# Reordering the per-slot software pipeline plan of the row-wise ViT tower, with the token-finishing stage moved to the end of the preceding slot

A Trainium2 kernel in raw Bass, reviewed for correctness before it was run.

## The reference

~~~python
import numpy as np
import jax
import jax.numpy as jnp
def _softmax(x, axis=-1):
    return jax.nn.softmax(x, axis=axis)
def _gelu(x):
    return jax.nn.gelu(x, approximate=True)
def _silu(x):
    return jax.nn.silu(x)
def _sigmoid(x):
    return jax.nn.sigmoid(x)
def _layernorm(x, axis=-1, eps=1e-05):
    m = jnp.mean(x, axis=axis, keepdims=True)
    v = jnp.var(x, axis=axis, keepdims=True)
    return (x - m) / jnp.sqrt(v + eps)
def _scatter_add(tgt, idx, src, axis=0):
    return tgt.at[idx].add(src)
def _segment_sum(src, seg, n):
    return jax.ops.segment_sum(src, seg, n)
kernel_name = 'mk_vit_tower_d2_tok_img512_r4_03a5ab'
def setup_inputs(seed: int=0):
    np.random.seed(seed)
    _w = jnp.asarray
    def _rec_inputs():
        import jax
        import jax.numpy as jnp
        _rk = jax.random.key(seed)
        x = -0.000356955 + 1 * jax.random.normal(jax.random.fold_in(_rk, 1), (64, 3, 224, 224), jnp.float32)
        return x
    x = _rec_inputs()
    def _L0_tok_setup():
        import jax, jax.numpy as jnp
        import numpy as np
        P = 16
        SHIFT = P // 2
        EPS = 1e-05
        def _shift2d(img, dy, dx):
            H, W = (img.shape[2], img.shape[3])
            pad = ((0, 0), (0, 0), (max(dy, 0), max(-dy, 0)), (max(dx, 0), max(-dx, 0)))
            z = jnp.pad(img, pad)
            return z[:, :, max(-dy, 0):max(-dy, 0) + H, max(-dx, 0):max(-dx, 0) + W]
        def _patchify(img):
            B, C, H, W = img.shape
            nH, nW = (H // P, W // P)
            t = img.reshape(B, C, nH, P, nW, P).transpose(0, 2, 4, 1, 3, 5)
            return t.reshape(B, nH * nW, C * P * P)
        key = jax.random.key(seed)
        ks = jax.random.split(key, 8)
        B, C, H, Wd = (128, 3, 224, 224)
        embed_dim = 128
        d_main = embed_dim // 2
        d_shift = embed_dim // 8
        fan_in = C * P * P
        std = 0.02
        x = jax.random.normal(ks[0], (B, C, H, Wd), dtype=jnp.float32)
        W_main = jax.random.normal(ks[1], (d_main, fan_in), dtype=jnp.float32) * std
        b_main = jnp.zeros((d_main,), dtype=jnp.float32)
        W_sx = jax.random.normal(ks[2], (d_shift, fan_in), dtype=jnp.float32) * std
        b_sx = jnp.zeros((d_shift,), dtype=jnp.float32)
        W_sy = jax.random.normal(ks[3], (d_shift, fan_in), dtype=jnp.float32) * std
        b_sy = jnp.zeros((d_shift,), dtype=jnp.float32)
        ln_g = jnp.ones((embed_dim,), dtype=jnp.float32)
        ln_b = jnp.zeros((embed_dim,), dtype=jnp.float32)
        return {'x': x, 'W_main': W_main, 'b_main': b_main, 'W_sx': W_sx, 'b_sx': b_sx, 'W_sy': W_sy, 'b_sy': b_sy, 'ln_g': ln_g, 'ln_b': ln_b}
    _L0_tok_all = _L0_tok_setup()
    _L0_tok_in = {k: v for k, v in _L0_tok_all.items() if k in ('W_main', 'b_main', 'W_sx', 'b_sx', 'W_sy', 'b_sy', 'ln_g', 'ln_b')}
    del _L0_tok_all
    def _L0_attn_setup():
        import math
        import jax, jax.numpy as jnp
        import numpy as np
        INPUT_DIM = 128
        HIDDEN_DIM = 128
        BATCH = 8
        SEQ_LEN = 1024
        def _xavier(key, shape):
            fan_out, fan_in = shape
            limit = math.sqrt(6.0 / (fan_in + fan_out))
            return jax.random.uniform(key, shape, jnp.float32, -limit, limit)
        key = jax.random.key(seed)
        kx, kA, kB, kC, kD, kWg = jax.random.split(key, 6)
        return {'x': jax.random.normal(kx, (BATCH, SEQ_LEN, INPUT_DIM), jnp.float32), 'A': jax.random.uniform(kA, (HIDDEN_DIM,), jnp.float32, 0.8, 0.95), 'B': _xavier(kB, (HIDDEN_DIM, INPUT_DIM)), 'C': _xavier(kC, (HIDDEN_DIM, HIDDEN_DIM)), 'D': _xavier(kD, (HIDDEN_DIM, INPUT_DIM)), 'Wg': _xavier(kWg, (HIDDEN_DIM, INPUT_DIM)), 'bias_h': jnp.zeros((HIDDEN_DIM,), jnp.float32), 'bias_y': jnp.zeros((HIDDEN_DIM,), jnp.float32)}
    _L0_attn_all = _L0_attn_setup()
    _L0_attn_in = {k: v for k, v in _L0_attn_all.items() if k in ('A', 'B', 'C', 'D', 'Wg', 'bias_h', 'bias_y')}
    del _L0_attn_all
    def _L0_ffn_setup():
        import jax, jax.numpy as jnp
        import numpy as np
        MARK_AX = 0
        OP_MUL = 1
        OPCODE_BASE = 2
        ALU_LO, ALU_HI = (64, 80)
        AX_CARRY_LO, AX_CARRY_HI = (96, 112)
        OUTPUT_LO, OUTPUT_HI = (128, 144)
        NIB_A, NIB_B, RESULT, OP_START = (0, 1, 2, 3)
        GE_DIM = 160
        N_POS = 8
        N_LAYERS = 7
        OPCODE = 27
        def _decode_nibble(x16):
            return jnp.argmax(x16 > 0.5, axis=-1).astype(x16.dtype)
        key = jax.random.key(seed)
        k1, k2, k3 = jax.random.split(key, 3)
        x_bd = jax.random.uniform(k1, (4, 2048, 128), dtype=jnp.float32)
        W = jax.random.normal(k2, (N_LAYERS, GE_DIM, GE_DIM), dtype=jnp.float32) * 0.05
        b = jax.random.normal(k3, (N_LAYERS, GE_DIM), dtype=jnp.float32) * 0.01
        return {'x_bd': x_bd, 'W': W, 'b': b}
    _L0_ffn_all = _L0_ffn_setup()
    _L0_ffn_in = {k: v for k, v in _L0_ffn_all.items() if k in ('W', 'b')}
    del _L0_ffn_all
    def _L1_attn_setup():
        import jax, jax.numpy as jnp
        import numpy as np
        B, T, I, H, O = (32, 128, 128, 256, 128)
        key = jax.random.key(seed)
        ks = jax.random.split(key, 7)
        s_ih = 1.0 / np.sqrt(H)
        s_lin = 1.0 / np.sqrt(H)
        return {'x': jax.random.normal(ks[0], (B, T, I), dtype=jnp.float32), 'W_ih': jax.random.uniform(ks[1], (H, I), jnp.float32, -s_ih, s_ih), 'W_hh': jax.random.uniform(ks[2], (H, H), jnp.float32, -s_ih, s_ih), 'b_ih': jax.random.uniform(ks[3], (H,), jnp.float32, -s_ih, s_ih), 'b_hh': jax.random.uniform(ks[4], (H,), jnp.float32, -s_ih, s_ih), 'W_out': jax.random.uniform(ks[5], (O, H), jnp.float32, -s_lin, s_lin), 'b_out': jax.random.uniform(ks[6], (O,), jnp.float32, -s_lin, s_lin)}
    _L1_attn_all = _L1_attn_setup()
    _L1_attn_in = {k: v for k, v in _L1_attn_all.items() if k in ('W_ih', 'W_hh', 'b_ih', 'b_hh', 'W_out', 'b_out')}
    del _L1_attn_all
    def _L1_ffn_setup():
        import jax, jax.numpy as jnp
        import numpy as np
        B, N, D, E = (8, 2048, 128, 8)
        H = 2 * D
        key = jax.random.key(seed)
        ks = jax.random.split(key, 7)
        s = 0.02
        return {'x': jax.random.normal(ks[0], (B, N, D), dtype=jnp.float32), 'W1': jax.random.normal(ks[1], (E, D, H), dtype=jnp.float32) * s, 'b1': jnp.zeros((E, H), dtype=jnp.float32), 'W2': jax.random.normal(ks[2], (E, H, D), dtype=jnp.float32) * s, 'b2': jnp.zeros((E, D), dtype=jnp.float32), 'Wg': jax.random.normal(ks[3], (D, E), dtype=jnp.float32) * s, 'bg': jnp.zeros((E,), dtype=jnp.float32)}
    _L1_ffn_all = _L1_ffn_setup()
    _L1_ffn_in = {k: v for k, v in _L1_ffn_all.items() if k in ('W1', 'b1', 'W2', 'b2', 'Wg', 'bg')}
    del _L1_ffn_all
    return {'x': x, 'L0_tok_W_main': _L0_tok_in['W_main'], 'L0_tok_b_main': _L0_tok_in['b_main'], 'L0_tok_W_sx': _L0_tok_in['W_sx'], 'L0_tok_b_sx': _L0_tok_in['b_sx'], 'L0_tok_W_sy': _L0_tok_in['W_sy'], 'L0_tok_b_sy': _L0_tok_in['b_sy'], 'L0_tok_ln_g': _L0_tok_in['ln_g'], 'L0_tok_ln_b': _L0_tok_in['ln_b'], 'L0_attn_A': _L0_attn_in['A'], 'L0_attn_B': _L0_attn_in['B'], 'L0_attn_C': _L0_attn_in['C'], 'L0_attn_D': _L0_attn_in['D'], 'L0_attn_Wg': _L0_attn_in['Wg'], 'L0_attn_bias_h': _L0_attn_in['bias_h'], 'L0_attn_bias_y': _L0_attn_in['bias_y'], 'L0_ffn_W': _L0_ffn_in['W'], 'L0_ffn_b': _L0_ffn_in['b'], 'L1_attn_W_ih': _L1_attn_in['W_ih'], 'L1_attn_W_hh': _L1_attn_in['W_hh'], 'L1_attn_b_ih': _L1_attn_in['b_ih'], 'L1_attn_b_hh': _L1_attn_in['b_hh'], 'L1_attn_W_out': _L1_attn_in['W_out'], 'L1_attn_b_out': _L1_attn_in['b_out'], 'L1_ffn_W1': _L1_ffn_in['W1'], 'L1_ffn_b1': _L1_ffn_in['b1'], 'L1_ffn_W2': _L1_ffn_in['W2'], 'L1_ffn_b2': _L1_ffn_in['b2'], 'L1_ffn_Wg': _L1_ffn_in['Wg'], 'L1_ffn_bg': _L1_ffn_in['bg']}
def reference(x, L0_tok_W_main, L0_tok_b_main, L0_tok_W_sx, L0_tok_b_sx, L0_tok_W_sy, L0_tok_b_sy, L0_tok_ln_g, L0_tok_ln_b, L0_attn_A, L0_attn_B, L0_attn_C, L0_attn_D, L0_attn_Wg, L0_attn_bias_h, L0_attn_bias_y, L0_ffn_W, L0_ffn_b, L1_attn_W_ih, L1_attn_W_hh, L1_attn_b_ih, L1_attn_b_hh, L1_attn_W_out, L1_attn_b_out, L1_ffn_W1, L1_ffn_b1, L1_ffn_W2, L1_ffn_b2, L1_ffn_Wg, L1_ffn_bg):
    import jax
    import jax.numpy as jnp
    def _L0_tok_ref(x, W_main, b_main, W_sx, b_sx, W_sy, b_sy, ln_g, ln_b):
        import jax, jax.numpy as jnp
        import numpy as np
        P = 16
        SHIFT = P // 2
        EPS = 1e-05
        def _shift2d(img, dy, dx):
            H, W = (img.shape[2], img.shape[3])
            pad = ((0, 0), (0, 0), (max(dy, 0), max(-dy, 0)), (max(dx, 0), max(-dx, 0)))
            z = jnp.pad(img, pad)
            return z[:, :, max(-dy, 0):max(-dy, 0) + H, max(-dx, 0):max(-dx, 0) + W]
        def _patchify(img):
            B, C, H, W = img.shape
            nH, nW = (H // P, W // P)
            t = img.reshape(B, C, nH, P, nW, P).transpose(0, 2, 4, 1, 3, 5)
            return t.reshape(B, nH * nW, C * P * P)
        def proj(img, W, b):
            return jnp.einsum('bnf,of->bno', _patchify(img), W) + b
        main = proj(x, W_main, b_main)
        xl = proj(_shift2d(x, 0, -SHIFT), W_sx, b_sx)
        xr = proj(_shift2d(x, 0, SHIFT), W_sx, b_sx)
        yu = proj(_shift2d(x, -SHIFT, 0), W_sy, b_sy)
        yd = proj(_shift2d(x, SHIFT, 0), W_sy, b_sy)
        tok = jnp.concatenate([main, xl, xr, yu, yd], axis=-1)
        mu = jnp.mean(tok, axis=-1, keepdims=True)
        var = jnp.mean(jnp.square(tok - mu), axis=-1, keepdims=True)
        return (tok - mu) * jax.lax.rsqrt(var + EPS) * ln_g + ln_b
    def _L0_attn_ref(x, A, B, C, D, Wg, bias_h, bias_y):
        import math
        import jax, jax.numpy as jnp
        import numpy as np
        INPUT_DIM = 128
        HIDDEN_DIM = 128
        BATCH = 8
        SEQ_LEN = 1024
        def _xavier(key, shape):
            fan_out, fan_in = shape
            limit = math.sqrt(6.0 / (fan_in + fan_out))
            return jax.random.uniform(key, shape, jnp.float32, -limit, limit)
        hidden_dim = A.shape[0]
        g = jnp.clip(jax.nn.sigmoid(jnp.einsum('bti,hi->bth', x, Wg)), 0.05, 0.95)
        xB = jnp.einsum('bti,hi->bth', x, B)
        a_coef = 1.0 - g * (1.0 - A)
        b_coef = g * (xB + bias_h)
        def step(h, ab):
            a_t, b_t = ab
            h = a_t * h + b_t
            return (h, h)
        h0 = jnp.zeros((x.shape[0], hidden_dim), x.dtype)
        _, hs = jax.lax.scan(step, h0, (jnp.swapaxes(a_coef, 0, 1), jnp.swapaxes(b_coef, 0, 1)))
        hs = jnp.swapaxes(hs, 0, 1)
        scale = 1.0 / math.sqrt(hidden_dim)
        y = (jnp.einsum('bth,oh->bto', hs, C) + jnp.einsum('bti,hi->bth', x, D) + bias_y) * scale
        return y
    def _L0_ffn_ref(x_bd, W, b):
        import jax, jax.numpy as jnp
        import numpy as np
        MARK_AX = 0
        OP_MUL = 1
        OPCODE_BASE = 2
        ALU_LO, ALU_HI = (64, 80)
        AX_CARRY_LO, AX_CARRY_HI = (96, 112)
        OUTPUT_LO, OUTPUT_HI = (128, 144)
        NIB_A, NIB_B, RESULT, OP_START = (0, 1, 2, 3)
        GE_DIM = 160
        N_POS = 8
        N_LAYERS = 7
        OPCODE = 27
        def _decode_nibble(x16):
            return jnp.argmax(x16 > 0.5, axis=-1).astype(x16.dtype)
        B, S, D = x_bd.shape
        mask = (x_bd[..., MARK_AX] >= 0.5) & (x_bd[..., OP_MUL] >= 0.5)
        a_lo = _decode_nibble(x_bd[..., ALU_LO:ALU_LO + 16])
        a_hi = _decode_nibble(x_bd[..., ALU_HI:ALU_HI + 16])
        b_lo = _decode_nibble(x_bd[..., AX_CARRY_LO:AX_CARRY_LO + 16])
        b_hi = _decode_nibble(x_bd[..., AX_CARRY_HI:AX_CARRY_HI + 16])
        op_val = x_bd[..., OPCODE_BASE + OPCODE]
        x_ge = jnp.zeros((B, S, N_POS, GE_DIM), dtype=x_bd.dtype)
        x_ge = x_ge.at[..., 0, NIB_A].set(a_lo)
        x_ge = x_ge.at[..., 1, NIB_A].set(a_hi)
        x_ge = x_ge.at[..., 0, NIB_B].set(b_lo)
        x_ge = x_ge.at[..., 1, NIB_B].set(b_hi)
        x_ge = x_ge.at[..., :, OP_START + OPCODE].set(op_val[..., None])
        h = x_ge
        for i in range(N_LAYERS):
            h = jnp.einsum('bspd,ed->bspe', h, W[i]) + b[i]
            if i < N_LAYERS - 1:
                h = jax.nn.relu(h)
        res_lo = jnp.clip(jnp.round(h[..., 0, RESULT]), 0, 15).astype(jnp.int32)
        res_hi = jnp.clip(jnp.round(h[..., 1, RESULT]), 0, 15).astype(jnp.int32)
        m = mask[..., None].astype(x_bd.dtype)
        add_lo = 2.0 * jax.nn.one_hot(res_lo, 16, dtype=x_bd.dtype) * m
        add_hi = 2.0 * jax.nn.one_hot(res_hi, 16, dtype=x_bd.dtype) * m
        out = x_bd.at[..., OUTPUT_LO:OUTPUT_LO + 16].add(add_lo)
        out = out.at[..., OUTPUT_HI:OUTPUT_HI + 16].add(add_hi)
        return out
    def _L1_attn_ref(x, W_ih, W_hh, b_ih, b_hh, W_out, b_out):
        import jax, jax.numpy as jnp
        import numpy as np
        B, T, I, H, O = (32, 128, 128, 256, 128)
        xp = jnp.einsum('bti,hi->bth', x, W_ih) + b_ih + b_hh
        h0 = jnp.zeros((x.shape[0], W_hh.shape[0]), dtype=x.dtype)
        def step(h, xp_t):
            h = jax.nn.relu(xp_t + h @ W_hh.T)
            return (h, h)
        _, hs = jax.lax.scan(step, h0, jnp.swapaxes(xp, 0, 1))
        hs = jnp.swapaxes(hs, 0, 1)
        return jnp.einsum('bth,oh->bto', hs, W_out) + b_out
    def _L1_ffn_ref(x, W1, b1, W2, b2, Wg, bg):
        import jax, jax.numpy as jnp
        import numpy as np
        B, N, D, E = (8, 2048, 128, 8)
        H = 2 * D
        Bs, Ns, Ds = x.shape
        xf = x.reshape(Bs * Ns, Ds)
        logits = xf @ Wg + bg
        idx = jnp.argmax(logits, axis=-1)
        out = jnp.zeros_like(xf)
        num_experts = W1.shape[0]
        for e in range(num_experts):
            h = jax.nn.relu(xf @ W1[e] + b1[e])
            y = h @ W2[e] + b2[e]
            out = jnp.where((idx == e)[:, None], y, out)
        return out.reshape(Bs, Ns, Ds)
    h = _L0_tok_ref(x, L0_tok_W_main, L0_tok_b_main, L0_tok_W_sx, L0_tok_b_sx, L0_tok_W_sy, L0_tok_b_sy, L0_tok_ln_g, L0_tok_ln_b)
    h = h + _L0_attn_ref(_layernorm(h, axis=-1), L0_attn_A, L0_attn_B, L0_attn_C, L0_attn_D, L0_attn_Wg, L0_attn_bias_h, L0_attn_bias_y)
    h = h + _L0_ffn_ref(_layernorm(h, axis=-1), L0_ffn_W, L0_ffn_b)
    h = h + _L1_attn_ref(_layernorm(h, axis=-1), L1_attn_W_ih, L1_attn_W_hh, L1_attn_b_ih, L1_attn_b_hh, L1_attn_W_out, L1_attn_b_out)
    h = h + _L1_ffn_ref(_layernorm(h, axis=-1), L1_ffn_W1, L1_ffn_b1, L1_ffn_W2, L1_ffn_b2, L1_ffn_Wg, L1_ffn_bg)
    return h
_drawn_inputs = setup_inputs
def setup_inputs(seed=0):
    import zlib
    import numpy as np
    out = dict(_drawn_inputs(seed))
    spreads = {'L0_tok_b_main': (0.0, 0.1),
     'L0_tok_b_sx': (0.0, 0.1),
     'L0_tok_b_sy': (0.0, 0.1),
     'L0_tok_ln_g': (1.0, 0.2),
     'L0_tok_ln_b': (0.0, 0.1),
     'L0_attn_bias_h': (0.0, 0.1),
     'L0_attn_bias_y': (0.0, 0.752),
     'L1_ffn_b1': (0.0, 0.75),
     'L1_ffn_b2': (0.0, 0.1),
     'L1_ffn_bg': (0.0, 0.1)}
    factors = {'L1_attn_b_ih': 6.742, 'L1_attn_b_hh': 6.475, 'L1_attn_b_out': 2.823, 'L1_ffn_W1': 2.704}
    for name, (base, spread) in spreads.items():
        noise = np.random.default_rng([zlib.crc32(name.encode()), seed]).standard_normal(out[name].shape)
        drawn = base * np.exp(spread * noise) if base else spread * noise
        out[name] = jnp.asarray(drawn.astype(out[name].dtype))
    for name, factor in factors.items():
        out[name] = (out[name] * factor).astype(out[name].dtype)
    return out
~~~

## The kernel before

This version passed the check below.

Parts that the change does not touch are left out, as marked.

~~~python
from contextlib import ExitStack
import concourse.bass as bass
import numpy as np
from concourse import mybir
F32 = mybir.dt.float32
BF16 = mybir.dt.bfloat16
U32 = mybir.dt.uint32
I32 = mybir.dt.int32
ALU = mybir.AluOpType
ACT = mybir.ActivationFunctionType
AX = mybir.AxisListType
P = 128
B, SIDE, PATCH = 64, 14, 16
ROW = B * SIDE
HALF = ROW // 2
TILES = ROW // P
KC = 3 * PATCH * PATCH // P
PADDED = B * (SIDE + 1)
GROUP = 4
NE = 8
TOKENS = SIDE * ROW
TS = 256
MT = TS // P
CAP = TOKENS + TS
NTILES = (TOKENS + NE * (TS - 1)) // TS
WIDE = 2 * P + 4
WEXP = 4 * P + 4
NBUF = 8
NFIN = 4
NOWHERE = 60000.0
EPS = 1e-5
HSCALE = float(P) ** -0.5
SPANS = ((0, 4), (4, TILES))
V_TOKB, V_A, V_BH, V_BY, V_BO, NVEC = range(6)
LOOP = (2, 8)
LINKS = 21
POOL_LINKS = 10
PLAN = [
    ["finish_tok", "e", "xp1", "o0"],
    ["gates0", "o1"],
    ["open0", "gates1", "h4"],
    ["open1", "h4_add", "project0a", "project0b"],
    ["scan", "d", "project0c"],
    ["h4_stats", "y0", "y1", "h3n"],
    ["tok_stats", "h2", "keep0", "z5n", "project1a"],
    ["h2_add", "keep1", "xp2", "n1"],
    ["h2_stats", "xp3", "z5", "project1b"],
    ["logits"],
    ["h1_stats", "z3n", "project1c"],
    ["pick", "z1n"],
    ["keep2", "prefix", "z3"],
    ["keep3", "xp0", "place"],
]
JOBS = {"e": (("e", 0), ("e", 1), 1), "gates0": (("sigmoid", 0), ("inputs", 0), 1),
        "gates1": (("sigmoid", 1), ("inputs", 1), 1), "o0": (("o", 0), -1), "o1": (("o", 1), -1),
        "h4": (("h4", 0), ("h4", 1), -1), "y0": (("y", 0), 1), "y1": (("y", 1), 1),
        "h2": (("h2", 0), ("h2", 1), 1), "d": (("d", 0), ("d", 1), 2),
        "z5": (("z5", 0), ("z5", 1), -1), "logits": (("logits", 0), -1),
        "z3": (("z3", 0), ("z3", 1), 1), "prefix": (("prefix", 0), -1)}
PER_ROW = {"e": 2, "sigmoid": 2, "inputs": 2, "o": 2, "h4": 2, "y": 2, "h2": 2, "d": 2, "z5": 2,
           "logits": 1, "z3": 2, "prefix": 1, "project0": 1, "project1": 1}
GENERAL = 4
class Row:
    def __init__(self, base, off):
        self.base, self.off, self.par = base, off, off % 2
    def valid(self):
        return not isinstance(self.base, int) or 0 <= self.base + self.off < SIDE
    def shift(self, by):
        return Row(self.base, self.off + by)
    def first(self):
        return isinstance(self.base, int) and self.base + self.off == 0
    def early(self):
        return isinstance(self.base, int) and self.base + self.off < 2
    def index(self):
        return self.base + self.off
    def count(self, per_row, n):
        return self.base * per_row + (self.off * per_row + n)
    def pair_count(self, per_row):
        if isinstance(self.base, int):
            return per_row * ((self.base + self.off) // 2 + 1)
        return self.base * (per_row // 2) + per_row * (self.off // 2 + 1)
def bank_turns():
    turns = []
    for name in (name for group in PLAN for name in group if name in JOBS):
        *jobs, off = JOBS[name]
        turns += [(kind, number, off) for kind, number in jobs]
    return turns
def bank_of(kind, job):
    return [t[:2] for t in TURNS].index((kind, job)) % GENERAL
TURNS = bank_turns()
def steps_of(group):
    first = group // 2 * 2 * GROUP
    return range(first + group % 2, min(SIDE, first + 2 * GROUP), 2)
def build(nc, x, w_tok, w_attn, vectors, rows_gb, w_ih, w_hh, w_out, b_rnn, w_gate, b_gate,
          ident, first_ids, triangle, experts, places, out):
    with ExitStack() as ctx:
        def sb(name, shape, dt=F32):
            return ctx.enter_context(nc.sbuf_tensor(name, shape, dt))
        def psum(name):
            return ctx.enter_context(nc.psum_tensor(name, [P, 512], F32))
        def sem(name):
            return ctx.enter_context(nc.semaphore(name))
# ... lines 103 to 128 left out
        xs = [sb(f"xs{i}", [P, KC, ROW]) for i in range(2)]
        yp = [sb(f"yp{i}", [P, 1 + PADDED]) for i in range(2)]
        sh = [sb(f"sh{i}", [P, PADDED]) for i in range(2)]
        tok = [sb(f"tok{i}", [P, ROW]) for i in range(2)]
        tokT = sb("tokT", [P, TILES, P])
        h1 = [sb(f"h1_{i}", [P, TILES, P]) for i in range(2)]
# ... lines 135 to 143 left out
        h3 = [sb(f"h3_{i}", [P, TILES, P]) for i in range(2)]
        z3 = sb("z3", [P, TILES, P])
        z3f = sb("z3f", [P, ROW])
        hr = [sb(f"hr{i}", [P, SIDE, 2, B]) for i in range(2)]
# ... lines 148 to 155 left out
        onehotb = sb("onehotb", [P, TILES * NE], BF16)
        place = sb("place", [P, TILES, NE])
        placef = sb("placef", [P, TILES])
        placeu = [sb(f"placeu{i}", [P, TILES], U32) for i in range(2)]
# ... lines 160 to 180 left out
        fid = [sb(f"fid{i}", [P, MT], U32) for i in range(NFIN)]
        stats = {k: sb("stats_" + k, [P, TILES, 6]) for k in ("tok", "h1", "h2", "h4")}
        mv = {k: sb("mv_" + k, [P, TILES, 2]) for k in ("tok", "h1", "h2", "h4")}
        veps = {k: sb("veps_" + k, [P, TILES]) for k in ("tok", "h1", "h2", "h4", "h3")}
        minus_mean = {k: sb("minus_mean_" + k, [P, TILES]) for k in ("tok", "h1", "h2", "h4")}
        scale = {k: sb("scale_" + k, [P, TILES]) for k in ("tok", "h1", "h2", "h4", "h3")}
        shift = {k: sb("shift_" + k, [P, TILES]) for k in ("tok", "h1", "h2", "h4", "h3")}
        rstd = {k: sb("rstd_" + k, [P, TILES]) for k in ("h2", "h3")}
        one7, eps7 = sb("one7", [P, TILES]), sb("eps7", [P, TILES])
# ... lines 190 to 198 left out
        x_in = [sem("x_in0"), sem("x_in1")]
        shifts_in = [sem("shifts_in0"), sem("shifts_in1")]
        did = {p: sem("did_" + p) for p in PER_ROW}
        left = {p: sem("left_" + p) for p in PER_ROW}
        tok_done = sem("tok_done")
        stepped = sem("stepped")
# ... lines 205 to 210 left out
        xp_done = sem("xp_done")
        v = {n: sem("v_" + n) for n in ("logits", "place")}
        moments_done = {k: sem("moments_" + k) for k in ("tok", "h1", "h2", "h4")}
        scaled = {k: sem("scaled_" + k) for k in ("tok", "h1", "h2", "h4")}
        affine = sem("affine")
        n1_done, z1_done, z3_done, h3_done, z5_done = (
            sem(n + "_done") for n in ("n1", "z1", "z3", "h3", "z5"))
        scattered = [sem("scattered0"), sem("scattered1")]
        ends_known, tables_done, pads_in = sem("ends_known"), sem("tables_done"), sem("pads_in")
# ... lines 220 to 229 left out
        def wv(i):
            return vec[:, i:i + 1]
        def slot(eng, s, piece, before_step):
            for j, group in enumerate(PLAN):
                if s.valid():
                    before_step(s, j)
                for name in group:
                    piece(s, name)
        def all_slots(eng, piece, step, before=lambda: None, steady=lambda: None):
            for n in range(-4, LOOP[0] + 1):
                slot(eng, Row(0, n), piece, step)
            before()
            with eng.Fori(LOOP[0], LOOP[1] - 1, 2) as base:
                for n in range(2):
                    slot(eng, Row(base, n + 1), piece, step)
                steady()
            for n in range(LOOP[1] + 1, SIDE + 1):
                slot(eng, Row(0, n), piece, step)
        def write_pads(eng, some):
            eng.wait_ge(ends_known, 1)
            for e in some:
                at = eng.value_load(freeu[0:1, e:e + 1], min_val=0, max_val=NE * CAP - TS)
                eng.dma_start(places[bass.ds(at, TS), :].rearrange("(p m) f -> p m f", m=MT),
                              pad[:]).then_inc(pads_in, 16)
        block = ctx.enter_context(nc.Block())
        @block.sync
        def _(sp):
            sp.dma_start(wtok[:], w_tok).then_inc(wtok_in, 16)
            sp.dma_start(xs[0][:], x[0]).then_inc(x_in[0], 16)
            for dst, src in [(wattn, w_attn), (vec, vectors), (gb, rows_gb), (wih, w_ih),
                             (whh, w_hh), (wout, w_out), (brow, b_rnn), (wgate, w_gate),
                             (bgate, b_gate), (eye, ident), (ids, first_ids), (tri32, triangle)]:
                sp.dma_start(dst[:], src).then_inc(weights_in, 16)
            sp.dma_start(xs[1][:], x[1]).then_inc(x_in[1], 16)
            sp.wait_ge(split_done, 1)
            for i in range(3):
                sp.dma_start(bparts[i:i + 1, :], bsplit[0:1, i, :]).then_inc(bparts_in, 16)
            sp.wait_ge(consts_done, 1)
            def piece(s, name):
                if name == "xp1":
                    nxt = s.shift(5)
                    if nxt.valid() and not nxt.early():
                        sp.wait_ge(did["project1"], nxt.count(1, -1))
                        sp.dma_start(xs[nxt.par][:], x[nxt.index()]).then_inc(x_in[nxt.par], 16)
                if name == "finish_tok":
                    f, nxt = s.shift(2), s.shift(3)
                    if f.valid():
                        dst, mine = sh[f.par], yp[f.par]
                        if nxt.valid():
                            sp.wait_ge(left["project1"], nxt.count(1, 1))
                        if f.first():
                            sp.dma_start(dst[112:128, :], zeros[0:16, :]).then_inc(shifts_in[0], 16)
                        s_in = shifts_in[f.par]
                        sp.dma_start(dst[64:80, 0:PADDED - 1], mine[80:96, 2:]).then_inc(s_in, 16)
                        sp.dma_start(dst[80:96, :], mine[64:80, 0:PADDED]).then_inc(s_in, 16)
                        below = yp[nxt.par][112:128, 1:] if nxt.valid() else zeros[0:16, :]
                        sp.dma_start(dst[96:112, :], below).then_inc(s_in, 16)
                        if nxt.valid():
                            if not f.first():
                                sp.wait_ge(tok_done, f.count(1, 0))
                            sp.dma_start(sh[nxt.par][112:128, :], mine[96:112, 1:])\
                                .then_inc(shifts_in[nxt.par], 16)
            all_slots(sp, piece, lambda s, j: None)
            write_pads(sp, range(0, NE, 2))
            sp.wait_ge(pads_in, 16 * NE)
            for i in range(2):
                sp.wait_ge(scattered[i], 16 * TILES * SIDE // 2)
            sp.wait_ge(tables_done, 1)
            def load(t, i, first):
                if not first:
                    sp.wait_ge(t_fin, t - NBUF + 1)
                at = sp.value_load(tileu["place"][0:1, bass.ds(t, 1)], min_val=0,
                                   max_val=NE * CAP - TS)
                sp.dma_start(rows[i][:], places[bass.ds(at, TS), :].rearrange(
                    "(p m) f -> p m f", m=MT)).then_inc(tile_in[i], 16)
                e = sp.value_load(tileu["expert"][0:1, bass.ds(t, 1)], min_val=0, max_val=NE - 1)
                sp.dma_start(wexp[i][:], experts[bass.ds(e, 1), :, :].rearrange(
                    "e p w -> (e p) w")).then_inc(tile_in[i], 16)
            for i in range(NBUF):
                load(i, i, True)
            with sp.Fori(NBUF, NTILES - NBUF + 1, NBUF) as t:
                for i in range(NBUF):
                    load(t + i, i, False)
        @block.tensor
        def _(pe):
            pe.wait_ge(wtok_in, 16)
            def claim(s, name, job):
                t = [turn[:2] for turn in TURNS].index((name, job))
                before = [(s, b) for b in range(t - GENERAL, -1, -GENERAL)]
                before += [(s.shift(-1), b) for b in reversed(range(len(TURNS)))
                           if b % GENERAL == t % GENERAL]
                for at, b in before:
                    p, j, off = TURNS[b]
                    if at.shift(off).valid():
                        pe.wait_ge(left[p], at.shift(off).count(PER_ROW[p], j + 1))
                        break
                return bank[t % GENERAL]
            def transposes(s, r, name, src):
                for c, (a, b) in enumerate(SPANS):
                    dst = claim(s, name, c)
                    for m in range(a, b):
                        ins = pe.transpose(dst[:, (m - a) * P:(m - a + 1) * P], src(m), eye[:])
                    ins.then_inc(did[name], 1)
            def piece(s, name):
                u, w, v_, d = s.shift(1), s.shift(-1), s.shift(4), s.shift(2)
                if name.startswith("project") and v_.valid():
                    c, part = int(name[7]), "abc".index(name[8])
                    if part == 0 and not v_.first():
                        pe.wait_ge(left[name[:8]], v_.count(1, 0))
                    if part == 0 and c == 0:
                        pe.wait_ge(x_in[v_.par], v_.pair_count(16))
                    for k in range(part * KC // 3, (part + 1) * KC // 3):
                        ins = pe.matmul(pbank[c][:, 0:HALF], wtok[:, k, :],
                                        xs[v_.par][:, k, c * HALF:(c + 1) * HALF],
                                        start=(k == 0), stop=(k == KC - 1))
                    if part == 2:
                        ins.then_inc(did[name[:8]], 1)
                if name == "d" and d.valid():
                    if d.first():
# ... lines 349 to 351 left out
                    pe.wait_ge(tok_done, d.count(1, 1))
                    transposes(s, d, "d", lambda m: tok[d.par][:, m * P:(m + 1) * P])
                if name.startswith("xp"):
                    inputs_of_group(s if name != "xp0" else u, int(name[2]))
                if name == "e" and u.valid():
                    pe.wait_ge(z1_done, u.count(1, 1))
                    transposes(s, u, "e", lambda m: z1[:, m, :])
                if name in ("gates0", "gates1") and u.valid():
                    c = int(name[5])
                    pe.wait_ge(left["e"], u.count(2, 2))
                    for i, kind in enumerate(("sigmoid", "inputs")):
                        dst = claim(s, kind, c)
                        pe.matmul(dst[:, 0:HALF], wattn[:, i, :],
                                  z1f[:, c * HALF:(c + 1) * HALF], start=True, stop=True)\
                            .then_inc(did[kind], 1)
                if name in ("y0", "y1") and u.valid():
                    c = int(name[1])
                    dst = claim(s, "y", c)
# ... lines 370 to 373 left out
                    pe.matmul(dst[:, 0:HALF], wattn[:, 2, :],
                              hs[u.par][:, c * HALF:(c + 1) * HALF],
                              start=False, stop=True).then_inc(did["y"], 1)
                if name == "h2" and u.valid():
                    pe.wait_ge(left["y"], u.count(2, 2))
                    transposes(s, u, "h2", lambda m: ys[:, m * P:(m + 1) * P])
                if name == "z3" and u.valid():
                    pe.wait_ge(z3_done, u.count(1, 1))
                    transposes(s, u, "z3", lambda m: z3[:, m, :])
                if name in ("o0", "o1") and w.valid():
# ... lines 384 to 386 left out
                    for k in range(2):
                        states = hr[w.par][:, :, k, c * B // 2:(c + 1) * B // 2]\
                            .rearrange("p j b -> p b j")
                        ins = pe.matmul(dst[:, 0:HALF], wout[:, k, :], states,
                                        start=(k == 0), stop=(k == 1))
                    ins.then_inc(did["o"], 1)
                if name == "h4" and w.valid():
                    pe.wait_ge(left["o"], w.count(2, 2))
                    transposes(s, w, "h4", lambda m: os_[:, m * P:(m + 1) * P])
                if name == "z5" and w.valid():
                    pe.wait_ge(z5_done, w.count(1, 1))
                    transposes(s, w, "z5", lambda m: zh[w.par][:, m, 0:P])
                if name == "logits" and w.valid():
                    pe.wait_ge(left["z5"], w.count(2, 2))
                    dst = claim(s, name, 0)
                    for m in range(TILES):
                        ins = pe.matmul(dst[:, m * NE:(m + 1) * NE],
                                        z5f[:, m * P:(m + 1) * P], wgate[:],
                                        start=True, stop=True)
                    ins.then_inc(did[name], 1)
                if name == "prefix" and w.valid():
                    pe.wait_ge(v["logits"], w.count(1, 1))
# ... lines 409 to 415 left out
                    for m in range(TILES):
                        ins = pe.matmul(dst[:, wide:wide + NE], ones[:],
                                        onehotb[:, m * NE:(m + 1) * NE],
                                        start=False, stop=(m == TILES - 1), skip_group_check=True)
                    ins.then_inc(did[name], 1)
            def inputs_of_group(r, g):
                if not r.valid():
# ... lines 423 to 425 left out
                if g == 0:
                    pe.wait_ge(left["z3"], r.count(2, 2))
                if not r.first() or g >= 2:
                    pe.wait_ge(kept, r.count(4, g - 1))
# ... lines 430 to 500 left out
        def _(act):
            act.wait_ge(weights_in, 16 * 12)
            act.wait_ge(zeroed, 1)
            def leave(r, name, job, dst, src, func=ACT.Identity, **kw):
                act.wait_ge(did[name], r.count(PER_ROW[name], job + 1))
                nc.scalar.activation(dst, src, func, **kw).then_inc(left[name], 1)
            def turn_bank(name, job):
                return bank[bank_of(name, job)]
# ... lines 509 to 517 left out
            def piece(s, name):
                u, w, v_, d = s.shift(1), s.shift(-1), s.shift(4), s.shift(2)
                if name.startswith("project") and name[8] == "c" and v_.valid():
                    c, name = int(name[7]), name[:8]
                    src = pbank[c]
                    act.wait_ge(did[name], v_.count(1, 1))
                    if c == 0 and not v_.early():
                        act.wait_ge(tok_done, v_.count(1, -1))
                        act.wait_ge(shifts_in[(v_.par + 1) % 2], v_.shift(-1).pair_count(64) - 48)
                        act.wait_ge(did["d"], v_.count(2, -2))
                    nc.scalar.activation(tok[v_.par][0:64, c * HALF:(c + 1) * HALF],
                                         src[0:64, 0:HALF], ACT.Identity, bias=vec[0:64, 0:1])
                    dst = yp[v_.par][64:128, 1:].rearrange("p (b j) -> p b j", j=SIDE + 1)[
                        :, c * B // 2:(c + 1) * B // 2, 0:SIDE]
                    nc.scalar.activation(dst, src[64:128, 0:HALF].rearrange(
                        "p (b j) -> p b j", j=SIDE), ACT.Identity).then_inc(left[name], 1)
                if name == "d" and d.valid():
                    leave_transposes(d, "d", lambda a, b: tokT[:, a:b, :])
# ... lines 536 to 551 left out
                if name.startswith("keep") and s.valid():
# ... lines 553 to 555 left out
                    if g == 0 and not s.early():
                        act.wait_ge(did["o"], s.count(2, -2))
                    nc.scalar.activation(
                        hr[s.par][:, steps[0]:steps[-1] + 1:2, :, :],
                        rbank[g % 2][:, 0:len(steps) * 2 * B].rearrange(
                            "p (j m b) -> p j m b", m=2, b=B), ACT.Relu).then_inc(kept, 1)
                if name == "n1" and d.valid():
                    act.wait_ge(scaled["tok"], d.count(1, 1))
                    normalise(h1[d.par], tokT, "tok").then_inc(n1_done, 1)
                if name == "z1n" and d.valid():
                    act.wait_ge(scaled["h1"], d.count(1, 1))
                    if not d.first():
                        act.wait_ge(did["e"], d.count(2, 0))
                    normalise(z1, h1[d.par], "h1").then_inc(z1_done, 1)
                if name == "z3n" and u.valid():
                    act.wait_ge(scaled["h2"], u.count(1, 1))
                    if not u.first():
                        act.wait_ge(did["z3"], u.count(2, 0))
                    normalise(z3, h2, "h3").then_inc(z3_done, 1)
                if name == "h3n" and s.valid():
                    if not s.early():
                        act.wait_ge(left["h4"], s.count(2, -2))
                    normalise(h3[s.par], h2, "h2").then_inc(h3_done, 1)
                if name == "z5n" and w.valid():
                    act.wait_ge(scaled["h4"], w.count(1, 1))
                    mine = zh[w.par]
                    normalise(mine, mine[:, :, P:2 * P], "h4").then_inc(z5_done, 1)
                if name == "z3" and u.valid():
                    if not u.first():
# ... lines 585 to 624 left out
        def _(pool):
# ... lines 626 to 645 left out
            def scale_and_shift(s, r, key):
                pool.wait_ge(moments_done[key], r.count(1, 1))
                link(small(scale[key], veps[key], minus_half, ALU.pow), s)
                small(shift[key], minus_mean[key], scale[key], ALU.mult).then_inc(scaled[key], 1)
            def piece(s, name):
                u, w, d = s.shift(1), s.shift(-1), s.shift(2)
# ... lines 652 to 663 left out
                if name == "h2_stats" and u.valid():
# ... lines 665 to 672 left out
                    link(small(scale["h3"], scale["h2"], rstd["h3"], ALU.mult), s)
                    small(shift["h2"], minus_mean["h2"], rstd["h2"], ALU.mult)
                    small(shift["h3"], minus_mean["h2"], scale["h3"], ALU.mult)\
                        .then_inc(scaled["h2"], 1)
                if name == "h4_stats" and w.valid():
                    scale_and_shift(s, w, "h4")
                if name == "place" and w.valid():
                    pool.wait_ge(v["place"], w.count(1, 1))
                    carry()
                    for m in range(TILES):
# ... lines 683 to 688 left out
            def tile_out(t, i):
                pool.wait_ge(t_fin, t + 1)
                if not isinstance(t, int) or t:
                    pool.wait_ge(t_carried, t)
                carry(1, t_carried)
# ... lines 694 to 706 left out
        def _(dve):
# ... lines 708 to 716 left out
            for i in range(2):
                link(dve.memset(yp[i][:], 0.0))
            dve.sem_inc(zeroed, 1)
            link(dve.memset(one7[:], 1.0))
# ... lines 721 to 724 left out
            link(dve.memset(ones3[:], 1.0))
            link(dve.memset(row8["one"][:], 1.0))
            link(dve.memset(pad[:], 0.0))
            link(dve.memset(pad[:, :, 2 * P:2 * P + 1], NOWHERE))
            for i in range(2):
                link(dve.memset(zh[i][:, :, 2 * P:WIDE], 0.0))
            for e in range(NE):
                link(dve.memset(rank[:, e:e + 1], float(NE - e)))
                link(dve.memset(region[:, e:e + 1], float(e * CAP)))
            for t in range(NTILES):
                ins = dve.memset(tilex[:, t, :], float(t))
            link(ins)
            link(dve.tensor_copy(free[:], region[:]))
            dve.wait_ge(weights_in, 16 * 12)
            link(dve.tensor_tensor(brow[:, 0, :], brow[:, 0, :], brow[:, 1, :], ALU.add))
            for i in range(3):
                link(dve.tensor_copy(bsplit[:, i, :], brow[:, 0, :]))
                link(dve.tensor_tensor(brow[:, 0, :], brow[:, 0, :], bsplit[:, i, :],
                                       ALU.subtract))
                link(dve.tensor_copy(whhp[i][:], whh[:]))
                link(dve.tensor_tensor(whh[:], whh[:], whhp[i][:], ALU.subtract))
            dve.sem_inc(split_done, 1)
            link(dve.tensor_copy(tri[:], tri32[:]))
            link(dve.tensor_scalar(byscaled[:], wv(V_BY), HSCALE, None, ALU.mult))
            link(dve.tensor_scalar(a_minus_1[:], wv(V_A), -1.0, None, ALU.add))
            dve.sem_inc(consts_done, 1)
            def turn_bank(name, job):
                return bank[bank_of(name, job)]
            links_before = [0]
            def steady():
                turns = (LOOP[1] - LOOP[0]) // 2
                assert links[0] - links_before[0] == 2 * LINKS, links[0] - links_before[0]
                links[0] += (turns - 1) * 2 * LINKS
            def moments(s, key, src):
                for m in range(TILES):
                    ins = dve.bn_stats(stats[key][:, m, :], src[:, m, :])
                link(ins, s)
                dve.memset(scratch[:], 0.0).then_inc(scratched, 1)
                for m in range(TILES):
                    ins = dve.bn_aggr(mv[key][:, m, :], stats[key][:, m, :])
                link(ins, s)
                dve.tensor_scalar(minus_mean[key][:], mv[key][:, :, 0], -1.0, None, ALU.mult)
                dve.tensor_scalar(veps[key][:], mv[key][:, :, 1], EPS, None, ALU.add)\
                    .then_inc(moments_done[key], 1)
            def piece(s, name):
                u, w, d = s.shift(1), s.shift(-1), s.shift(2)
                if name == "finish_tok" and d.valid():
                    dve.wait_ge(shifts_in[d.par], d.pair_count(64))
                    dve.wait_ge(left["project1"], d.count(1, 1))
                    if not d.early():
                        dve.wait_ge(did["d"], d.count(2, -2))
                    own = yp[d.par][64:128, 1:].rearrange("p (b j) -> p b j", j=SIDE + 1)
                    other = sh[d.par][64:128, :].rearrange("p (b j) -> p b j", j=SIDE + 1)
                    dve.scalar_tensor_tensor(
                        tok[d.par][64:128, :].rearrange("p (b j) -> p b j", j=SIDE),
                        own[:, :, 0:SIDE], vec[64:128, 0:1], other[:, :, 0:SIDE],
                        ALU.add, ALU.add).then_inc(tok_done, 1)
                if name == "tok_stats" and d.valid():
                    dve.wait_ge(left["d"], d.count(2, 2))
                    moments(s, "tok", tokT)
                if name == "h1_stats" and d.valid():
                    dve.wait_ge(affine, d.count(2, 2))
                    moments(s, "h1", h1[d.par])
                if name in ("open0", "open1") and u.valid():
                    c = int(name[4])
                    cols = slice(c * HALF, (c + 1) * HALF)
                    dve.wait_ge(left["sigmoid"], u.count(2, c + 1))
                    dve.tensor_scalar(gate[:, cols], gate[:, cols], 0.05, 0.95, ALU.max, ALU.min)\
                        .then_inc(clipped, 1)
                    dve.wait_ge(clipped, u.count(2, c + 1))
                    dve.wait_ge(did["inputs"], u.count(2, c + 1))
                    dve.scalar_tensor_tensor(inp[:, cols], turn_bank("inputs", c)[:, 0:HALF],
                                             wv(V_BH), gate[:, cols], ALU.add, ALU.mult)\
                        .then_inc(left["inputs"], 1)
                if name == "scan" and u.valid():
                    dve.wait_ge(left["inputs"], u.count(2, 2))
                    dve.wait_ge(decayed, u.count(2, 2))
                    a3 = decay[:].rearrange("p (b j) -> p b j", j=SIDE)
                    b3 = inp[:].rearrange("p (b j) -> p b j", j=SIDE)
                    if not u.first():
                        before = hs[1 - u.par][:].rearrange("p (b j) -> p b j", j=SIDE)
                        link(dve.tensor_tensor(first_term[:], a3[:, :, 0], before[:, :, SIDE - 1],
                                               ALU.mult), s)
                        link(dve.tensor_tensor(b3[:, :, 0], b3[:, :, 0], first_term[:], ALU.add), s)
                    link(dve.memset(a3[:, :, 0], 0.0), s)
                    if not u.early():
                        dve.wait_ge(did["y"], u.count(2, -2))
                    dve.tensor_tensor_scan(hs[u.par][:], decay[:], inp[:], 0.0, ALU.mult, ALU.add)\
                        .then_inc(scan_done, 1)
                    dve.wait_ge(scan_done, u.count(1, 1))
                if name == "h2_add" and u.valid():
                    if not u.first():
                        dve.wait_ge(h3_done, u.count(1, 0))
                    for c, (a, b) in enumerate(SPANS):
                        dve.wait_ge(did["h2"], u.count(2, c + 1))
                        dve.tensor_tensor(h2[:, a:b, :], h1[u.par][:, a:b, :],
                                          turn_bank("h2", c)[:, 0:(b - a) * P].rearrange(
                                              "p (m f) -> p m f", f=P), ALU.add)\
                            .then_inc(left["h2"], 1)
                if name == "h2_stats" and u.valid():
                    dve.wait_ge(left["h2"], u.count(2, 2))
                    moments(s, "h2", h2)
                if name == "h4_add" and w.valid():
                    mine = zh[w.par]
                    if not w.early():
                        dve.wait_ge(scattered[w.par], w.pair_count(16 * TILES) - 16 * TILES)
                    dve.wait_ge(h3_done, w.count(1, 1))
                    for c, (a, b) in enumerate(SPANS):
                        dve.wait_ge(did["h4"], w.count(2, c + 1))
                        dve.tensor_tensor(mine[:, a:b, P:2 * P], h3[w.par][:, a:b, :],
                                          turn_bank("h4", c)[:, 0:(b - a) * P].rearrange(
                                              "p (m f) -> p m f", f=P), ALU.add)\
                            .then_inc(left["h4"], 1)
                    link(dve.tensor_copy(mine[:, :, 2 * P], ids[:]), s)
                    link(dve.tensor_scalar(ids[:], ids[:], float(ROW), None, ALU.add), s)
                if name == "h4_stats" and w.valid():
                    dve.wait_ge(left["h4"], w.count(2, 2))
                    moments(s, "h4", zh[w.par][:, :, P:2 * P])
                if name == "pick" and w.valid():
                    dve.wait_ge(did["logits"], w.count(1, 1))
                    lg_in = turn_bank("logits", 0)[:, 0:TILES * NE].rearrange(
                        "p (m e) -> p m e", e=NE)
                    dve.tensor_tensor(lg[:], lg_in, bgate[:].unsqueeze(1).broadcast_to(
                        [P, TILES, NE]), ALU.add).then_inc(left["logits"], 1)
                    dve.wait_ge(left["logits"], w.count(1, 1))
                    link(dve.tensor_reduce(lmax[:], lg[:], AX.X, ALU.max), s)
                    link(dve.tensor_tensor(lg[:], lg[:], lmax[:].unsqueeze(2).broadcast_to(
# ... lines 852 to 854 left out
                    link(dve.tensor_reduce(lmax[:], lg[:], AX.X, ALU.max), s)
                    if not w.first():
                        dve.wait_ge(did["prefix"], w.count(1, 0))
                    link(dve.tensor_tensor(onehot[:], lmax[:].unsqueeze(2).broadcast_to(
                        [P, TILES, NE]), rank[:].unsqueeze(1).broadcast_to([P, TILES, NE]),
                        ALU.is_equal), s)
                    dve.tensor_copy(onehotb[:].rearrange("p (m e) -> p m e", e=NE), onehot[:])\
                        .then_inc(v["logits"], 1)
                if name == "place" and w.valid():
                    dve.wait_ge(did["prefix"], w.count(1, 1))
                    src = turn_bank("prefix", 0)
                    wide = TILES * NE
                    link(dve.tensor_tensor(place[:], src[:, 0:wide].rearrange(
                        "p (m e) -> p m e", e=NE), free[:].unsqueeze(1).broadcast_to(
                            [P, TILES, NE]), ALU.add), s)
                    dve.tensor_tensor(free[:], free[:], src[:, wide:wide + NE], ALU.add)\
                        .then_inc(left["prefix"], 1)
                    link(dve.tensor_tensor(place[:], place[:], onehot[:], ALU.mult), s)
                    link(dve.tensor_reduce(placef[:], place[:], AX.X, ALU.add), s)
                    if not w.early():
                        dve.wait_ge(scattered[w.par], w.pair_count(16 * TILES) - 16 * TILES)
                    dve.tensor_copy(placeu[w.par][:], placef[:]).then_inc(v["place"], 1)
                    dve.wait_ge(left["prefix"], w.count(1, 1))
            def step(s, j):
                if s.first() and j == 0:
# ... lines 880 to 976 left out
def kernel(**inputs):
# ... lines 978 to 1009 left out
    args = [nc.dram_tensor(f"in_{k}", t.shape, mybir.dt.from_np(t.dtype),
                           kind="ExternalInput").ap() for k, t in arrays.items()]
    places = nc.dram_tensor("places", (NE * CAP, WIDE), F32, kind="Internal").ap()
    out = nc.dram_tensor("out", (TOKENS, P), F32, kind="ExternalOutput").ap()
# ... lines 1014 to 1019 left out
~~~

## The change

The change re-sorts the fourteen groups of `PLAN`, so that work the engines wait on is issued earlier between the recurrence steps. Token transposes, their statistics, `n1`, `h1_stats` and `z1n` move forward in the slot. The parts of the patch projection are spread anew over the groups, and `z5` and `prefix` take new places. `finish_tok` now runs late in the slot that projects its lower neighbour, on row `s+3` instead of `s+2`, so that `d` can start at the top of the next slot. The PSUM bank rotation follows by itself, because `TURNS` is computed from `PLAN`.

~~~diff
--- before.py
+++ after.py
@@ -35,22 +35,22 @@
 LOOP = (2, 8)
 LINKS = 21
 POOL_LINKS = 10
 PLAN = [
-    ["finish_tok", "e", "xp1", "o0"],
-    ["gates0", "o1"],
-    ["open0", "gates1", "h4"],
-    ["open1", "h4_add", "project0a", "project0b"],
-    ["scan", "d", "project0c"],
-    ["h4_stats", "y0", "y1", "h3n"],
-    ["tok_stats", "h2", "keep0", "z5n", "project1a"],
-    ["h2_add", "keep1", "xp2", "n1"],
-    ["h2_stats", "xp3", "z5", "project1b"],
+    ["e", "xp1", "d"],
+    ["gates0", "tok_stats", "o0"],
+    ["open0", "gates1"],
+    ["open1", "o1", "n1", "project0a"],
+    ["scan", "h4", "project0b"],
+    ["h4_add", "y0", "y1", "h3n"],
+    ["h1_stats", "h2", "keep0"],
+    ["h2_add", "h4_stats", "xp2", "keep1", "z1n", "project0c", "project1a"],
+    ["h2_stats", "xp3", "z5n", "project1b"],
+    ["project1c"],
+    ["z5", "z3n"],
     ["logits"],
-    ["h1_stats", "z3n", "project1c"],
-    ["pick", "z1n"],
-    ["keep2", "prefix", "z3"],
-    ["keep3", "xp0", "place"],
+    ["keep2", "finish_tok", "pick", "z3"],
+    ["keep3", "xp0", "prefix", "place"],
 ]
 JOBS = {"e": (("e", 0), ("e", 1), 1), "gates0": (("sigmoid", 0), ("inputs", 0), 1),
         "gates1": (("sigmoid", 1), ("inputs", 1), 1), "o0": (("o", 0), -1), "o1": (("o", 1), -1),
         "h4": (("h4", 0), ("h4", 1), -1), "y0": (("y", 0), 1), "y1": (("y", 1), 1),
@@ -271,9 +271,9 @@
                     if nxt.valid() and not nxt.early():
                         sp.wait_ge(did["project1"], nxt.count(1, -1))
                         sp.dma_start(xs[nxt.par][:], x[nxt.index()]).then_inc(x_in[nxt.par], 16)
                 if name == "finish_tok":
-                    f, nxt = s.shift(2), s.shift(3)
+                    f, nxt = s.shift(3), s.shift(4)
                     if f.valid():
                         dst, mine = sh[f.par], yp[f.par]
                         if nxt.valid():
                             sp.wait_ge(left["project1"], nxt.count(1, 1))
@@ -766,18 +766,18 @@
                 dve.tensor_scalar(minus_mean[key][:], mv[key][:, :, 0], -1.0, None, ALU.mult)
                 dve.tensor_scalar(veps[key][:], mv[key][:, :, 1], EPS, None, ALU.add)\
                     .then_inc(moments_done[key], 1)
             def piece(s, name):
-                u, w, d = s.shift(1), s.shift(-1), s.shift(2)
-                if name == "finish_tok" and d.valid():
-                    dve.wait_ge(shifts_in[d.par], d.pair_count(64))
-                    dve.wait_ge(left["project1"], d.count(1, 1))
-                    if not d.early():
-                        dve.wait_ge(did["d"], d.count(2, -2))
-                    own = yp[d.par][64:128, 1:].rearrange("p (b j) -> p b j", j=SIDE + 1)
-                    other = sh[d.par][64:128, :].rearrange("p (b j) -> p b j", j=SIDE + 1)
+                u, w, f, d = s.shift(1), s.shift(-1), s.shift(3), s.shift(2)
+                if name == "finish_tok" and f.valid():
+                    dve.wait_ge(shifts_in[f.par], f.pair_count(64))
+                    dve.wait_ge(left["project1"], f.count(1, 1))
+                    if not f.early():
+                        dve.wait_ge(did["d"], f.count(2, -2))
+                    own = yp[f.par][64:128, 1:].rearrange("p (b j) -> p b j", j=SIDE + 1)
+                    other = sh[f.par][64:128, :].rearrange("p (b j) -> p b j", j=SIDE + 1)
                     dve.scalar_tensor_tensor(
-                        tok[d.par][64:128, :].rearrange("p (b j) -> p b j", j=SIDE),
+                        tok[f.par][64:128, :].rearrange("p (b j) -> p b j", j=SIDE),
                         own[:, :, 0:SIDE], vec[64:128, 0:1], other[:, :, 0:SIDE],
                         ALU.add, ALU.add).then_inc(tok_done, 1)
                 if name == "tok_stats" and d.valid():
                     dve.wait_ge(left["d"], d.count(2, 2))
~~~

## The check

The check is the build for the chip, then a run in the instruction-level simulator with its race detector on. The run must end, and the outputs must be finite and agree with the reference within bounds. The ways it can end:

A. it passes
B. a data race: two accesses to the same memory (SBUF, PSUM or DRAM) that nothing orders, a PSUM bank conflict among them
C. a semaphore race: a wait that different increments can meet, or an increment or clear that is not ordered with a wait and can change what the wait sees
D. deadlock or hang: instructions wait on each other for ever, whether the build finds the cycle, the simulator stops, or the run times out
E. NaN or inf turns up in an output or on the way
F. wrong values: finite, but they differ from the reference by more than the check allows
G. a read of memory that was never written or still holds another tile's data, or an access out of bounds
H. the build refuses the kernel: no space, an operand or instruction that the hardware rules do not allow, or a check of the builder such as low-precision accumulation
I. the chip stops the program with an error

## The review, before the run

Every old piece name appears exactly once in the new `PLAN`, and there are still 14 groups. Links per steady slot therefore stay at `LINKS` and `POOL_LINKS`.

**Token stage, the riskiest part.** At slot s, row s+4 is projected and `finish_tok` takes f = s+3, so `nxt` = s+4.
- SP and DVE both use `shift(3)`. PE, ACT and Pool keep d = s+2, which was finished in slot s-1.
- SP's sequence is unchanged: `xp1` for row s+5, then finish of s+3. `left["project1"]` for s+4 comes from ACT group 9, ahead of DVE's group 12.
- ACT overwrites `yp[v_.par]` only after `tok_done` reaches v-1 and `pair_count(64) - 48` is met. The latter is the 112:128 copy issued by finish of v-2. The other three copies of row v-1 wait for row v's `left["project1"]`, so no other increment can meet that wait.
- `sh` is rewritten behind `sp.wait_ge(tok_done, f.count(1, 0))`.
- `tok` is rewritten behind `did["d"]`: 2v-2 covers row s+2, transposed in group 0 of the same slot.
- Edges: f = 0 falls at slot -3 and f = 13 at slot 10, where `nxt` is invalid. Loop slots 3 to 8 give f = 6 to 11, all valid with the right parity.

**PSUM banks.** The turns are e0 e1 d0 d1 sig0 inp0 o0 sig1 inp1 o1 h40 h41 y0 y1 h20 h21 z50 z51 logits z30 z31 prefix, 22 in all.
- PE runs its pieces in that order.
- Bank 0: e0, sig0, inp1, y0, z50, z31. Bank 1: e1, inp0, o1, y1, z51, prefix. Bank 2: d0, o0, h40, h20, logits. Bank 3: d1, sig1, h41, h21, z30.
- Each claim waits for the preceding valid user's `left`. In the epilogue every bank still has a user in each slot, so looking back one slot is enough.

**Deadlock.** DVE in group j may need PE only up to about group j+1, because later recurrence steps need DVE.
- `tok_stats` (1) needs `d` (0). `open0` (2) needs `gates0` (1). `h4_add` (5) needs `h4` (4). `h2_add` (7) needs `h2` (6) and `h3n` (5). `pick` (12) needs `logits` (11). `place` (13) needs `prefix` (13), which needs `pick` (12).
- PE against DVE: `o1` (3) needs `open0` (2), `y0` (5) needs `open1` and `scan`, and `h2` (6) needs `h4_add` (5).
- ACT and Pool: `tok_stats` 1, `n1` 3, `h1_stats` 6, `z1n` 7; `h4_stats` 7, `z5n` 8, `z5` 10; `h2_stats` 8, `z3n` 10, `z3` 12. All run forward.
- Recurrence: the last steps of `keep0` to `keep3` are 6, 7, 12 and 13, equal to their groups. `xp2` (7) precedes step 8 and `xp3` (8) precedes step 9. `xp0` follows `z3` and `keep2`.

**Buffers reused under implied order.**
- `h1[d.par]`: `n1` has no direct wait on `h2_add` of row s. `scaled["tok"]` comes from DVE's `tok_stats`, which follows that `h2_add` by one slot.
- `tokT`: the next `d` copy follows ACT's wait for `scaled["h1"]` in `z1n`, which comes after `n1_done` through Pool's `affine` and DVE's `h1_stats`, and `n1` waited for the statistics.
- `veps`/`scale` tok: guarded through `n1`, then the next `left["d"]`. For h1: `z1n`, next `n1`, `affine`. For h4: `z5n`, `logits`, `pick`. For h2: `h3_done`.
- `z1`, `z3`, `h2`, `h3`, `hr` and `zh` have explicit waits whose producers still run earlier.

**Elsewhere.** The `project0` and `project1` parts stay in a, b, c order in their own banks. `d.first()` is still PE's first use of `eye`. The expert phase starts after all scatters, so the new last bank users are drained. The arithmetic is unchanged.

The place that deserves least trust is the `finish_tok` handshake, together with the parts of ACT and Pool that are left out and could hold an order-dependent assumption.

Chances: A 0.90, B 0.04, C 0.01, D 0.03, E 0.003, F 0.01, G 0.004, H 0.002, I 0.001.
Forecast: A

## The result

The version passed the check.

## Which parts matter

Each of these was run through the same check:

- the change without its part at lines 39 to 52 (from `["finish_tok", "e", "xp1", "o0"],`) of the kernel before: deadlocked ("DeadlockException: Deadlock detected! / simulate(): machine quiescent with 43 timeline(s) still parked — deadlock: /   core 0 I-6565: parked on SemWait { wait: SyncWait { sync_type: semaphore, id: 154, ant_name: Some("scaled_tok"), wait_mode: sem_ge_imm, wait_value: Some(1), wait_reg: None }, receive_overhead_ns: 8 }")
- the change without its part at lines 275 to 275 (from `f, nxt = s.shift(2), s.shift(3)`) of the kernel before: passed the check
- the change without its part at lines 770 to 779 (from `u, w, d = s.shift(1), s.shift(-1), s.shift(2)`) of the kernel before: deadlocked ("DeadlockException: Deadlock detected! / simulate(): machine quiescent with 55 timeline(s) still parked — deadlock: /   core 0 I-6555: parked on SemWait { wait: SyncWait { sync_type: semaphore, id: 115, ant_name: Some("did_d"), wait_mode: sem_ge_imm, wait_value: Some(1), wait_reg: None }, receive_overhead_ns: 8 }")

## Why

**`finish_tok` against `d` and `tok_stats`.** PE transposes row s+2 in group 0 of slot s, behind `pe.wait_ge(tok_done, d.count(1, 1))`. DVE must therefore have run `finish_tok` for that row before it reaches `tok_stats` in group 1. DVE now finishes `f = s.shift(3)` in group 12, so row s+2 was finished in slot s-1.

The run without the DVE part decides this. There, DVE finishes row 0 in group 12 of slot -2. Earlier in its own order, in group 1 of slot -2, it waits at `dve.wait_ge(left["d"], d.count(2, 2))`. That needs ACT's copy, ACT needs `did["d"]`, and PE waits for `tok_done` at 1, which stands behind DVE's own wait. The printed waiter, `did_d` at 1, fits ACT's `leave` for row 0, job 0.

**`finish_tok` against `project1c` and `n1`.** DVE's finish waits for `shifts_in`. Where `nxt` is valid, SP issues the copies that complete its count after `sp.wait_ge(left["project1"], nxt.count(1, 1))`, which is ACT's group 9 for row s+4 in the new plan. Before that group ACT waits on DVE for `n1` (3), `z1n` (7) and `z5n` (8). Their statistics are in DVE groups 1, 6 and 7, all ahead of group 12, so none of these three waits closes a cycle.

The run with the old `PLAN` and the new shifts shows the opposite order.
- Slot -3 gets through: only row 1's projection is live on PE and ACT.
- In slot -2, DVE's group 0 finishes row 1 and needs `left["project1"]` at 3. That is ACT's group 10 for row 2.
- ACT stands in group 7 at `act.wait_ge(scaled["tok"], d.count(1, 1))`, value 1.
- That value comes through Pool from DVE's `tok_stats`, group 6, behind DVE's own finish.

The printed `scaled_tok` at 1 is this wait.

**The SP shift is not needed.** With SP left at `s.shift(2), s.shift(3)` the check still passed. SP's printed pieces are only `xp1` and `finish_tok`, so the change merely puts the load of row r+3 before or after the copies for row r. That load waits for `did["project1"]` at r+2. The copies wait for `left["project1"]` at the same r+2, which implies it. Load first therefore adds no wait to the copies. Copies first makes the load also wait for `left["project1"]` at r+2 and, past row 0, for `tok_done` at r.

**Buffers.**
- From row 2 on, ACT rewrites `tok` and `yp` for row v only after `tok_done` at v-1, `did["d"]` at 2v-2, and `pair_count(64) - 48`. For v = 3 the last is 80: 64 from row 0 and 16 from the early 112:128 copy for row 2. The other three copies for row 2 wait for row 3's `left["project1"]`, so they cannot fill that count.
- `n1` writes `h1[d.par]`, last read by `h2_add` one slot earlier. DVE waited `left["h2"]` in `h2_stats` before the `tok_stats` that leads to `scaled["tok"]`.

**Banks.** `TURNS` is derived from `PLAN`, and `claim`, `turn_bank` and `bank_of` all read it. The banks of the 22 turns are recomputed together, and each claim waits for the previous valid user's `left`. A hand-written bank number could have broken here (not run).

**Not settled.** The whole plan was reverted at once, so no run isolates the other moved pieces. Each deadlock report prints one waiter; the cycles above come from the code. Pieces in left-out lines rest on the pass alone. No run shows whether the new order is faster.

## On a chip

The pass gives no time, so whether the new order helps on a chip is open; the Trainium skill's page "TensorE: Matmul & The Clock Gate" says idle gaps of about 3.4 µs halve the PE clock, so where the projection parts now sit could matter either way. Nothing shown measures it.

## The review in hindsight

The forecast of a pass was right. The deciding step was: "`left["project1"]` for s+4 comes from ACT group 9, ahead of DVE's group 12", together with d = s+2 being "finished in slot s-1". The two deadlocked runs break exactly these two orders.

The review's "SP and DVE both use `shift(3)`" is true, but it did not ask whether the two have to agree. The run with SP left at `shift(2)` passed. Comparing the load's `did["project1"]` count with the copies' `left["project1"]` count for the same row would have shown that SP's slot label is free here. A smaller gap is that the deadlock list gave ACT's order as "`tok_stats` 1, `n1` 3" without tying it to `finish_tok`; the cycle through `n1`, DVE's finish and `project1c` was never written out, though its pieces were all there.

## What to carry to other kernels

When a stage moves to another place in a software pipeline, check the row offset and the place in the plan as one change: here the new plan without DVE's new offset deadlocked, and so did the new offsets without the new plan. For each engine, list the in-order waits ahead of the instruction that another engine needs, and look for a path that returns to the same queue. An engine whose queue holds a few DMAs behind waits may tolerate a different slot label; to judge it, compare the semaphore counts it waits for, and what its DMAs read and write, in both orders.
